# A change to a kernel

A Trainium2 kernel in Tile for eight cores. Each change is traced through the code before it is run; then its result is given, and at the end why.

## The inputs

From the reference program:

~~~python
kernel_name = 'mk_conv_attn_hybrid_d2_conv_nhwc512_r2_d53e91'
~~~

The reference program's inputs, by name, type and shape, before any split over the cores:

~~~text
x: bfloat16 [4, 32, 32, 256]
L0_conv_W_theta: bfloat16 [256, 32]
L0_conv_b_theta: bfloat16 [32]
L0_conv_W_phi: bfloat16 [256, 32]
L0_conv_b_phi: bfloat16 [32]
L0_conv_W_g: bfloat16 [256, 32]
L0_conv_b_g: bfloat16 [32]
L0_conv_W_out: bfloat16 [32, 256]
L0_conv_b_out: bfloat16 [256]
L1_attn_w_qkv: bfloat16 [768, 256]
L1_attn_w_out: bfloat16 [256, 256]
L1_attn_b_out: bfloat16 [256]
L1_ffn_W_gate: bfloat16 [256, 16]
L1_ffn_W1: bfloat16 [16, 256, 512]
L1_ffn_W2: bfloat16 [16, 512, 256]
~~~

## The kernel

This version passes the check below. Lines that stand in the diff are not repeated here, as marked.

~~~python
import numpy as np
from concourse import bass, mybir
from concourse.libnrt import PhysicalAddress, get_dma_mask_from_physical, logical_to_physical_core_id
F16 = mybir.dt.float16
F32 = mybir.dt.float32
BF = mybir.dt.bfloat16
I32 = mybir.dt.int32
U32 = mybir.dt.uint32
AF = mybir.ActivationFunctionType
OP = mybir.AluOpType
AX = mybir.AxisListType
ET = mybir.EngineType
TB = 128
NOVF = 7
SCR = 1152
NCOL = SCR + TB
def input_shard_spec():
    return {"x": (("core_a", "core_b"), None, None, None)}
def _consts():
    c16 = np.zeros((128, 304), np.float16)
    c16[:, 0:128] = np.eye(128)
    c16[:, 128:256] = np.triu(np.ones((128, 128)), 1)
    for p in range(128):
        c16[p, 256 + p // 8] = 0.125
    c16[:, 272:288] = np.arange(16)
    c16[:, 288:296] = np.arange(128)[:, None] + 128 * np.arange(8)[None, :]
    return c16
def _peer(arm, r):
    dst = logical_to_physical_core_id(arm.logical - arm.logical % 8 + r, arm.node_id_4)
    pa = PhysicalAddress.from_phys(dst)
    return {"pid": pa.pnc, "routing_id": pa.rid, "dma_engine_mask": get_dma_mask_from_physical(arm.pa.phys, dst)}
def kernel(tc, ins, outs):
    nc = tc.nc
    T, A, V, G = nc.tensor, nc.scalar, nc.vector, nc.gpsimd
    import ml_dtypes
    c16_d = nc.inline_tensor(_consts(), name="c16_d")
    idb_d = nc.inline_tensor(np.eye(128).astype(ml_dtypes.bfloat16), name="idb_d")
    iota_d = nc.inline_tensor(np.tile(2 * np.arange(1024), (128, 1)).astype(np.float16), name="iota_d")
    o7_d = nc.inline_tensor(np.repeat(np.arange(NOVF), 16)[None, :].astype(np.float32), name="o7_d")
    pid = nc.partition_id([ET.SP])
    hb = pid % 2
    ob = 1 - hb
    with (
        tc.sbuf_pool(name="sb", bufs=1) as sb,
        tc.sbuf_pool(name="wk", bufs=2) as wk,
        tc.psum_pool(name="pu", bufs=2) as pu,
        tc.psum_pool(name="pg", bufs=4) as pg,
    ):
        def unit():
            return pu.tile([128, 2, 512], F32, name="u")
        def gbank(dt=F32):
            return pg.tile([128, 512 if dt == F32 else 1024], dt, name="g", tag="g")
        sx = sb.tile([128, 1152], F16, name="sx")
# ... lines 54 to 63 stand in the diff
            nc.sync.dma_start(out=x[:, 4 * i:4 * i + 4], in_=x_d[bass.ds(r0, 512)].rearrange("(j p) c -> p j c", p=128))
        wtp = sb.tile([128, 3, 2, 32], BF, name="wtp")
        bcol = sb.tile([128, 3], BF, name="bcol")
        for i, n in enumerate(("theta", "phi", "g")):
            nc.scalar.dma_start(out=wtp[:, i], in_=ins[f"L0_conv_W_{n}"].rearrange("(k p) f -> p k f", p=128))
        for i, n in enumerate(("theta", "phi")):
            nc.scalar.dma_start(out=bcol[:, i:i + 1], in_=ins[f"L0_conv_b_{n}"][None, :, None].to_broadcast([4, 32, 1]))
        c16 = sb.tile([128, 304], F16, name="c16")
        nc.sync.dma_start(out=c16[:], in_=c16_d[:, :])
        idh, tri, avg, io16, sid = c16[:, 0:128], c16[:, 128:256], c16[:, 256:272], c16[:, 272:288], c16[:, 288:296]
        wo0 = sb.tile([33, 256], BF, name="wo0")
        nc.sync.dma_start(out=bcol[0:32, 2:3], in_=ins["L0_conv_b_g"][:, None])
        nc.sync.dma_start(out=wo0[0:32], in_=ins["L0_conv_W_out"][:, :])
        nc.sync.dma_start(out=wo0[32:33], in_=ins["L0_conv_b_out"][None, :])
        wr = sb.tile([128, 5, 256], BF, name="wr")
        for i, r0 in enumerate((hb * 128, ob * 128, 256 + hb * 128, 256 + ob * 128, 512 + hb * 128)):
            nc.sync.dma_start(out=wr[:, i], in_=ins["L1_attn_w_qkv"][bass.ds(r0, 128)])
        wor = sb.tile([128, 2, 2, 128], BF, name="wor")
        for i, r0 in enumerate((hb * 128, ob * 128)):
            nc.sync.dma_start(out=wor[:, :, i], in_=ins["L1_attn_w_out"][:, bass.ds(r0, 128)].rearrange("(k p) c -> p k c", p=128))
        bo1 = sb.tile([1, 256], BF, name="bo1")
        nc.sync.dma_start(out=bo1[:], in_=ins["L1_attn_b_out"][None, :])
        wg = sb.tile([128, 2, 16], BF, name="wg")
        nc.sync.dma_start(out=wg[:], in_=ins["L1_ffn_W_gate"].rearrange("(k p) e -> p k e", p=128))
        iota = sb.tile([128, 1024], F16, name="iota")
        o7 = sb.tile([1, NOVF, 16], F32, name="o7")
        nc.sync.dma_start(out=iota[:], in_=iota_d[:, :])
        nc.sync.dma_start(out=o7[:], in_=o7_d.rearrange("a (i e) -> a i e", e=16))
        W1 = sb.tile([128, 16, 2, 512], BF, name="W1")
        W2 = sb.tile([128, 16, 4, 256], BF, name="W2")
        for q4 in range(4):
            nc.sync.dma_start(out=W1[:, 4 * q4:4 * q4 + 4], in_=ins["L1_ffn_W1"][4 * q4:4 * q4 + 4].rearrange("e (k p) h -> p e k h", p=128))
            nc.sync.dma_start(out=W2[:, 4 * q4:4 * q4 + 4], in_=ins["L1_ffn_W2"][4 * q4:4 * q4 + 4].rearrange("e (k p) h -> p e k h", p=128))
        ones = sb.tile([128, 128], F16, name="ones")
        V.memset(ones[:], 1.0)
        onesb = sb.tile([1, 128], BF, name="onesb")
        G.memset(onesb[:], 1.0)
        epsc = sb.tile([128, 1], F32, name="epsc")
# ... lines 102 to 112 stand in the diff
        for k in range(2):
            for j in range(4):
                T.transpose(p[:, (4 * k + j) * 128:(4 * k + j + 1) * 128], x[:, half * 4 + j, k * 128:(k + 1) * 128], idb[:])
        V.tensor_copy(xT[:, 0, half * 512:(half + 1) * 512], p[:, 0:512])
        A.copy(xT[:, 1, half * 512:(half + 1) * 512], p[:, 512:1024])
    wrep = sb.tile([128, 2, 2, 4, 32], BF, name="wrep")
    for i in range(2):
        V.tensor_copy(wrep[:, i], wtp[:, i, :, None, :].to_broadcast([128, 2, 4, 32]))
    bf32 = sb.tile([128, 2], F32, name="bf32")
    V.tensor_copy(bf32[:], bcol[:, 0:2])
    th = sb.tile([128, 512], F16, name="th")
    ph = sb.tile([128, 1024], F16, name="ph")
    for i, half in ((0, 0), (1, 0), (1, 1)):
        p = gbank()
        for k in range(2):
            T.matmul(p[:], lhsT=wrep[:, i, k].rearrange("p r f -> p (r f)"), rhs=xT[:, k, half * 512:half * 512 + 512], start=k == 0, stop=k == 1)
        dst = (th if i == 0 else ph)[:, half * 512:half * 512 + 512]
        if half == 0 and i == 1:
            V.tensor_scalar(dst, p[:], bf32[:, i:i + 1], None, OP.add)
        else:
            A.activation(dst, p[:], AF.Identity, bias=bf32[:, i:i + 1])
    ga = sb.tile([128, 8, 33], F16, name="ga")
    G.memset(ga[:, :, 32:33], 1.0)
    p = gbank()
    for c in range(8):
        for k in range(2):
            T.matmul(p[:, c * 32:c * 32 + 32], lhsT=xT[:, k, c * 128:c * 128 + 128], rhs=wtp[:, 2, k], start=k == 0, stop=k == 1)
    A.copy(ga[:, :, 0:32], p[:, 0:256].rearrange("p (c f) -> p c f", f=32))
    bgl = sb.tile([32, 33], BF, name="bgl")
    G.memset(bgl[:], 0.0)
    G.tensor_copy(bgl[:, 32:33], bcol[0:32, 2:3])
    wa = sb.tile([33, 257], F16, name="wa")
    G.memset(wa[0:32, 256:257], 0.0)
    G.memset(wa[32:33, 256:257], 1.0)
    G.tensor_copy(wa[0:32, 0:256], wo0[0:32])
    p = gbank()
    T.matmul(p[0:33, 0:256], lhsT=bgl[:], rhs=wo0[0:32], start=True, stop=True)
    V.tensor_tensor(wa[32:33, 0:256], p[32:33, 0:256], wo0[32:33], OP.add)
# ... lines 151 to 157 stand in the diff
        st = wk.tile([128, 6], F32, name="st", bufs=4)
        V.bn_stats(st[:], src[:, c])
        V.bn_aggr(mv[:, c], st[:])
# ... lines 161 to 171 stand in the diff
        for j in range(2):
            r = 32 * ((2 * c + j) % 4)
            T.matmul(u[:, j], lhsT=th[r:r + 32, c * 128:c * 128 + 128], rhs=ph[r:r + 32, j * 512:j * 512 + 512], start=True, stop=True)
        nm = wk.tile([128, 1], F32, name="nm", bufs=4)
        V.reduce_max(nm[:], u[:], AX.XY, negate=True)
        es[c] = e = wk.tile([128, 8, 128], F16, name="e0", bufs=3)
        A.activation(e[:].rearrange("p m n -> p (m n)"), u[:].rearrange("p j n -> p (j n)"), AF.Exp, bias=nm[:])
    def turn(c):
        p = gbank(F16)
        for m in range(8):
            T.transpose(p[:, m * 128:m * 128 + 128], es[c][:, m], idh)
        ts[c] = eT = wk.tile([128, 8, 128], F16, name="eT", bufs=3)
        return p, eT
# ... lines 185 to 203 stand in the diff
            T.transpose(pT[:, k * 128:k * 128 + 128], xn[:, c, k * 128:k * 128 + 128], idh)
        for k in range(2):
# ... lines 206 to 233 stand in the diff
        p = gbank()
        for k in range(2):
            T.matmul(p[:], lhsT=wT[:, g, k], rhs=xnT[:, k], start=k == 0, stop=k == 1)
        A.activation(q[:, g], p[:], AF.Copy, scale=SC)
    ql = sb.tile([128, 128], F16, name="ql")
    kl = sb.tile([128, 2, 128], F16, name="kl")
    for half, (act, lm) in enumerate(((xnT, xlT), (pxnT, pxlT))):
        p = gbank()
        for i, w in enumerate((0, 2, 3)):
            for k in range(2):
                T.matmul(p[:, i * 64:i * 64 + 64], lhsT=wT[:, w, k], rhs=lm[:, k], start=k == 0, stop=k == 1)
        hs = slice(half * 64, half * 64 + 64)
        A.activation(ql[:, hs], p[:, 0:64], AF.Copy, scale=SC)
        V.tensor_copy(kl[:, 0, hs], p[:, 64:128])
        V.tensor_copy(kl[:, 1, 64 - half * 64:128 - half * 64], p[:, 128:192])
        p = gbank()
        for k in range(2):
            T.matmul(p[:], lhsT=wT[:, 2, k], rhs=act[:, k], start=k == 0, stop=k == 1)
        A.copy(kT[:, half * 512:half * 512 + 512], p[:])
        p = gbank()
        for c4 in range(4):
# ... lines 255 to 260 stand in the diff
    E2 = sb.tile([128, 4, 128], F32, name="E2")
    s2 = sb.tile([128, 4], F32, name="s2")
    for pr in range(2):
        u = unit()
        for j in range(2):
            r = 32 * (2 * pr + j)
            T.matmul(u[:, j, 0:128], lhsT=ql[r:r + 32], rhs=kl[r:r + 32, 0], start=True, stop=True)
        nm = wk.tile([128, 2], F32, name="nm2")
        V.reduce_max(nm[:], u[:, :, 0:128], AX.X, negate=True)
# ... lines 270 to 300 stand in the diff
        u = unit()
        r = 32 * h
        for j in range(2):
            T.matmul(u[:, j], lhsT=ql[r:r + 32], rhs=kT[r:r + 32, j * 512:j * 512 + 512], start=True, stop=True)
        nm = wk.tile([128, 1], F32, name="nm", bufs=4)
# ... lines 306 to 312 stand in the diff
    def k3_v(h):
        p = gbank()
        for c in range(8):
            T.matmul(p[:, 0:33], lhsT=ts[h][:, c], rhs=va[:, c, h], start=c == 0, stop=c == 7)
# ... lines 317 to 380 stand in the diff
    def l1_out(c):
        p = gbank()
        T.matmul(p[:, 0:256], lhsT=onesb[:], rhs=bo1[:], start=True, stop=False)
        for g in range(2):
            T.matmul(p[:, 0:256], lhsT=aT[:, g, c * 128:c * 128 + 128], rhs=woT[:, g].rearrange("p k c -> p (k c)"), start=False, stop=g == 1)
# ... lines 386 to 392 stand in the diff
            T.transpose(pT[:, k * 128:k * 128 + 128], xn2[:, c, k * 128:k * 128 + 128], idh)
        A.copy(xn2T[:, :, c * 128:c * 128 + 128], pT.rearrange("p (k n) -> p k n", k=2))
        ts[c] = p
    def l1_logits(c):
        p = ts[c]
        for k in range(2):
            T.matmul(p[:, 128:144], lhsT=xn2T[:, k, c * 128:c * 128 + 128], rhs=wg[:, k], start=k == 0, stop=k == 1)
# ... lines 400 to 406 stand in the diff
    for kk in range(2):
        V.tensor_tensor(oh[:, kk], io16[:, None, :].to_broadcast([128, 4, 16]), idxf[:, :, kk:kk + 1].to_broadcast([128, 4, 16]), OP.is_equal)
    M = sb.tile([128, 4, 16], F16, name="M")
    V.tensor_tensor(M[:], oh[:, 0], oh[:, 1], OP.add)
    p = gbank()
    for c in range(4):
        T.matmul(p[:, 64:80], lhsT=ones[:], rhs=M[:, c], start=c == 0, stop=c == 3)
    for c in range(4):
        for c2 in range(c):
            T.matmul(p[:, c * 16:c * 16 + 16], lhsT=ones[:], rhs=M[:, c2], start=c2 == 0, stop=False)
        T.matmul(p[:, c * 16:c * 16 + 16], lhsT=tri, rhs=M[:, c], start=c == 0, stop=True)
    cnt = sb.tile([128, 17], F32, name="cnt")
    V.memset(cnt[:, 0:1], 0.0)
    V.tensor_copy(cnt[:, 1:17], p[:, 64:80])
    inc_ = sb.tile([128, 17], F32, name="incl")
    V.tensor_tensor_scan(inc_[:], cnt[:], cnt[:], 0.0, OP.add, OP.bypass)
    off = inc_[:, 0:16]
    base = sb.tile([128, 4, 16], F32, name="base")
    V.tensor_tensor(base[:], p[:, 0:64].rearrange("p (c e) -> p c e", c=4), off[:, None, :].to_broadcast([128, 4, 16]), OP.add)
    tmp = sb.tile([128, 2, 4, 16], F32, name="tmp")
    V.tensor_tensor(tmp[:], base[:, None].to_broadcast([128, 2, 4, 16]), oh[:], OP.mult)
    pos = sb.tile([128, 2, 4], F32, name="pos")
    V.reduce_sum(pos[:], tmp[:], AX.X)
    psn = sb.tile([128, 4], F32, name="psn")
    V.scalar_tensor_tensor(psn[:], pos[:, 0], -1.0, pos[:, 1], OP.mult, OP.subtract)
    pdf = sb.tile([128, 4], F32, name="pdf")
    V.tensor_tensor(pdf[:], pos[:, 0], pos[:, 1], OP.subtract)
    V.scalar_tensor_tensor(pdf[:], pdf[:], -1.0, pdf[:], OP.mult, OP.max)
    V.tensor_scalar(pos[:], pos[:], 2.0, None, OP.mult)
    rint = sb.tile([1, 17 + 2 * NOVF], I32, name="rint")
    V.tensor_copy(rint[:, 0:16], off[0:1])
    P = sb.tile([128, 4, 1024], F16, name="P", tag="p8")
    for c in range(4):
        pa = wk.tile([128, 1024], F16, name="pa", tag="e0", bufs=3)
        if c % 2:
            A.activation(pa[:], iota[:], AF.Abs, bias=psn[:, c:c + 1])
            V.tensor_scalar(P[:, c], pa[:], pdf[:, c:c + 1], None, OP.is_equal)
        else:
            V.tensor_scalar(P[:, c], iota[:], pos[:, 0, c:c + 1], None, OP.is_equal)
            V.tensor_scalar(pa[:], iota[:], pos[:, 1, c:c + 1], None, OP.is_equal)
            V.tensor_tensor(P[:, c], P[:, c], pa[:], OP.add)
    xs = sb.tile([128, 2, NCOL], F16, name="xs")
    ys = sb.tile([128, 2, NCOL], F16, name="ys")
    G.memset(xs[:, :, 1024:NCOL], 0.0)
    us = [unit(), unit()]
    for c in range(4):
        for half in range(2):
            for k in range(2):
                T.matmul(us[half][:, k], lhsT=xn2[:, c, k * 128:k * 128 + 128], rhs=P[:, c, half * 512:half * 512 + 512], start=c == 0, stop=c == 3)
    A.copy(xs[:, :, 0:512], us[0][:])
    V.tensor_copy(xs[:, :, 512:1024], us[1][:])
    dl = sb.tile([128, 4, 16], F32, name="dl")
    V.tensor_tensor(dl[:], lg[:], m8[:, :, 0:1].to_broadcast([128, 4, 16]), OP.subtract)
    ex = sb.tile([128, 4, 16], F32, name="ex")
    A.activation(ex[:], dl[:], AF.Exp)
    sm = sb.tile([128, 4], F32, name="sm")
    V.reduce_sum(sm[:], ex[:], AX.X)
    V.reciprocal(sm[:], sm[:])
    V.tensor_tensor(ex[:], ex[:], M[:], OP.mult)
    Gt = sb.tile([128, 4, 16], F16, name="Gt")
    V.tensor_tensor(Gt[:], ex[:], sm[:, :, None].to_broadcast([128, 4, 16]), OP.mult)
    B8 = [128, 8, 16]
    Es = sb.tile(B8, F32, name="Es")
    El = sb.tile(B8, F32, name="El")
    V.tensor_tensor(Es[:], sid[:, :, None].to_broadcast(B8), off[:, None, :].to_broadcast(B8), OP.is_ge)
    V.tensor_tensor(El[:], sid[:, :, None].to_broadcast(B8), inc_[:, None, 1:17].to_broadcast(B8), OP.is_ge)
    V.tensor_tensor(Es[:], Es[:], El[:], OP.subtract)
    c1 = cnt[0:1, 1:17]
    ov = sb.tile([1, 16], F32, name="ov")
    ov2 = sb.tile([1, 16], F32, name="ov2")
    V.tensor_scalar(ov[:], c1, 128.5, None, OP.is_gt)
    for th_ in (256.5, 384.5):
        V.tensor_scalar(ov2[:], c1, th_, None, OP.is_gt)
        V.tensor_tensor(ov[:], ov[:], ov2[:], OP.add)
    oi = sb.tile([1, 16], F32, name="oi")
    V.tensor_tensor_scan(oi[:], ov[:], ov[:], 0.0, OP.add, OP.bypass)
    ox = sb.tile([1, 16], F32, name="ox")
    V.tensor_tensor(ox[:], oi[:], ov[:], OP.subtract)
    B7 = [1, NOVF, 16]
    ge = sb.tile(B7, F32, name="ge")
    V.tensor_tensor(ge[:], o7[:], ox[:, None, :].to_broadcast(B7), OP.is_ge)
    lt = sb.tile(B7, F32, name="lt")
    V.tensor_tensor(lt[:], o7[:], oi[:, None, :].to_broadcast(B7), OP.is_lt)
    sel = sb.tile(B7, F32, name="sel")
    V.tensor_tensor(sel[:], ge[:], lt[:], OP.mult)
    sA = sb.tile(B7, F32, name="sA")
    V.tensor_tensor(sA[:], o7[:], ox[:, None, :].to_broadcast(B7), OP.subtract)
    V.tensor_scalar(sA[:], sA[:], 128.0, 128.0, OP.mult, OP.add)
    cm = sb.tile([1, 16], F32, name="cm")
    V.tensor_scalar(cm[:], c1, -128.0, None, OP.add)
    V.tensor_tensor(sA[:], sA[:], cm[:, None, :].to_broadcast(B7), OP.min)
    V.tensor_tensor(sA[:], sA[:], off[0:1, None, :].to_broadcast(B7), OP.add)
    V.tensor_tensor(sA[:], sA[:], sel[:], OP.mult)
    se = sb.tile(B7, F32, name="se")
    V.tensor_tensor(se[:], sel[:], io16[0:1, None, :].to_broadcast(B7), OP.mult)
    ri = sb.tile([1, 1 + 2 * NOVF], F32, name="ri")
    V.tensor_copy(ri[:, 0:1], oi[:, 15:16])
    V.reduce_sum(ri[:, 1:1 + NOVF], sA[:], AX.X)
    V.reduce_sum(ri[:, 1 + NOVF:], se[:], AX.X)
    V.tensor_copy(rint[:, 16:], ri[:])
    def vload(ap, **kw):
# ... lines 508 to 521 stand in the diff
        y = gbank()
        for dc in range(2):
            for k in range(4):
# ... lines 525 to 534 stand in the diff
            c = e - 1
            p = unit()[:].rearrange("p a b -> p (a b)").bitcast(F16)[:, 0:1024]
            for s in range(8):
                T.transpose(p[:, s * 128:s * 128 + 128], P[:, c, s * 128:s * 128 + 128], idh)
            V.tensor_copy(PT[:, :, c * 128:c * 128 + 128], p.rearrange("p (s t) -> p s t", s=8))
        elif e == 5:
            u = unit()[:, 0]
            for s in range(8):
                for c in range(4):
# ... lines 544 to 561 stand in the diff
            s = 4 * s4 + i
            for k in range(2):
                T.transpose(p[:, (2 * i + k) * 128:(2 * i + k + 1) * 128], ys[:, k, s * 128:s * 128 + 128], idh)
            if s % 2:
# ... lines 566 to 592 stand in the diff
~~~

## The check

Each version is built for the chip and then run in the instruction-level simulator with its race detector on. The run must end, and the outputs must be finite and agree with the reference within bounds. A version can fail by a data race, a semaphore race, a deadlock, NaN or inf, wrong values, a read of memory that it has not written, or a refusal by the build. The simulator fills memory that was never written with NaN and refuses most reads of bytes that still belong to an earlier tile. Tile gives a tile its slot at its first write; tiles of one tag take their slots in the order in which the code first writes them, while other ready work may be reordered; a deadlock over slots is found when the kernel is built. The race detector takes semaphore waits and drains, with what follows from them, as order. Queue order serves between TensorE's matmuls and transposes, except in the row-tile case below; on another engine it does not order a compute instruction's write after an earlier compute instruction's read, whatever the distance. It also counts as data races, when nothing orders them, two engines on one PSUM bank and 32-partition quadrant, reads included; two matmuls from different row tiles of one tiling mode into one bank and quadrant; and two Pool instructions in which different Q7 cores both read or both write the same 16 partitions, the cores being counted from each operand's start partition. A wait on an engine's compute instruction covers its earlier compute instructions. Most reads of SBUF or PSUM bytes last written under another tensor's name are refused, padding included.

## Change 1, to the kernel above

~~~diff
--- before.py
+++ after.py
@@ -54,10 +54,10 @@
         rx = sb.tile([128, 1152], F16, name="rx")
         Z = sb.tile([128, 4, 32], F16, name="Z")
         Zp = sb.tile([128, 4, 32], F16, name="Zp")
-        every = sb.tile([128, 7, 2, 512], BF, name="every")
+        every = sb.tile([128, 7, 1024], BF, name="every")
         A.preload_act_table_set("natural_log_exp_and_others")
         x_d = ins["x"][0].rearrange("h w c -> (h w) c")
-        x = sb.tile([128, 8, 256], BF, name="x")
+        x = sb.tile([128, 8, 256], BF, name="x", tag="xx")
         idb = sb.tile([128, 128], BF, name="idb")
         nc.gpsimd.dma_start(out=idb[:], in_=idb_d[:, :])
         for i, r0 in enumerate((hb * 512, ob * 512)):
@@ -102,11 +102,11 @@
         V.memset(epsc[:], 1e-5)
         V.memset(every[:, 0:4], 0.0)
         G.memset(every[:, 4:7], 0.0)
-        with tc.collective(replica_groups=[list(range(8))], shared_outs=[rx[:], Zp[:], every[:]], sems=4) as cc:
+        with tc.collective(replica_groups=[list(range(8))], shared_outs=[rx[:], Zp[:], every[:]], sems=9) as cc:
             _body(**locals())
 def _body(tc, nc, T, A, V, G, cc, outs, sb, wk, unit, gbank, sx, rx, Z, Zp, every, x, idb, wtp, bcol, idh, tri, avg, io16, sid,
           wo0, wr, wor, bo1, wg, iota, o7, W1, W2, ones, onesb, epsc, **_):
-    s_x, s_z, s_o0, s_o1 = cc.sems
+    s_x, s_z, *s_o = cc.sems
     xT = sb.tile([128, 2, 1024], BF, name="xT", tag="x4")
     for half in range(2):
         p = gbank(BF)
@@ -151,7 +151,7 @@
     t = sb.tile([128, 4, 256], F32, name="t")
     mv = sb.tile([128, 4, 2], F32, name="mv")
     rstd = sb.tile([128, 4], F32, name="rstd")
-    xn = sb.tile([128, 4, 256], F16, name="xn")
+    xn = sb.tile([128, 4, 256], F16, name="xn", tag="n2")
     xnT = sx[:, 0:1024].rearrange("p (k n) -> p k n", k=2)
     xlT = sx[:, 1024:1152].rearrange("p (k n) -> p k n", k=2)
     def ln_stats(src, mv, rstd, c):
@@ -161,11 +161,9 @@
         lv = wk.tile([128, 1], F32, name="lv", bufs=4)
         A.activation(lv[:], mv[:, c, 1:2], AF.Ln, bias=epsc[:])
         A.activation(rstd[:, c:c + 1], lv[:], AF.Exp, scale=-0.5)
-    def pipeline(stages, n):
-        for step in range(n + len(stages) - 1):
-            for i in reversed(range(len(stages))):
-                if 0 <= step - i < n:
-                    stages[i](step - i)
+    def run(order, **stages):
+        for w in order.split():
+            stages[w[:-1]](int(w[-1]))
     es, ts = {}, {}
     def l0_scores(c):
         u = unit()
@@ -185,19 +183,21 @@
     def l0_turn(c):
         p, eT = turn(c)
         A.copy(eT[:].rearrange("p m n -> p (m n)"), p[:])
-    def l0_out(c):
-        p = gbank()
+    def l0_pv(c):
+        es[c] = p = gbank()
         for m in range(8):
             T.matmul(p[0:33, 0:128], lhsT=ga[:, m], rhs=ts[c][:, m], start=m == 0, stop=m == 7)
-        oT = wk.tile([33, 128], F16, name="oT")
+        ts[c] = oT = wk.tile([33, 128], F16, name="oT", bufs=3)
         V.tensor_copy(oT[:], p[0:33, 0:128])
+    def l0_out(c):
+        p, oT = es[c], ts[c]
         T.matmul(p[:, 128:385], lhsT=oT[:], rhs=wa[:], start=True, stop=True)
         rc = wk.tile([128, 1], F32, name="rc")
         V.reciprocal(rc[:], p[:, 384:385])
         V.scalar_tensor_tensor(t[:, c], p[:, 128:384], rc[:], x[:, c], OP.mult, OP.add)
         ln_stats(t, mv, rstd, c)
     def l0_norm(c):
-        G.tensor_scalar(xn[:, c], t[:, c], mv[:, c, 0:1], rstd[:, c:c + 1], OP.subtract, OP.mult)
+        V.tensor_scalar(xn[:, c], t[:, c], mv[:, c, 0:1], rstd[:, c:c + 1], OP.subtract, OP.mult)
         p = gbank()
         pT = p[:, 0:128].bitcast(F16)
         for k in range(2):
@@ -206,28 +206,31 @@
             T.matmul(p[:, 128 + k * 16:144 + k * 16], lhsT=xn[:, c, k * 128:k * 128 + 128], rhs=avg, start=True, stop=True)
         A.copy(xnT[:, :, c * 128:c * 128 + 128], pT.rearrange("p (k n) -> p k n", k=2))
         V.tensor_copy(xlT[:, :, c * 16:c * 16 + 16], p[:, 128:160].rearrange("p (k n) -> p k n", k=2))
-    pipeline([l0_scores, l0_turn, l0_out, l0_norm], 4)
+    wT = sb.tile([128, 5, 2, 128], BF, name="wT")
+    woT = sb.tile([128, 2, 2, 128], BF, name="woT")
+    def weights(j):
+        p = gbank(BF)
+        if j < 2:
+            i0, n = ((0, 4), (4, 1))[j]
+            for i in range(n):
+                for k in range(2):
+                    T.transpose(p[:, (i * 2 + k) * 128:(i * 2 + k + 1) * 128], wr[:, i0 + i, k * 128:(k + 1) * 128], idb[:])
+            A.copy(wT[:, i0:i0 + n].rearrange("p i k c -> p (i k c)"), p[:, 0:n * 256])
+        else:
+            for g in range(2):
+                for k in range(2):
+                    T.transpose(p[:, (g * 2 + k) * 128:(g * 2 + k + 1) * 128], wor[:, k, g], idb[:])
+            A.copy(woT[:].rearrange("p i k c -> p (i k c)"), p[:, 0:512])
+    run("s0 s1 t0 s2 t1 p0 s3 t2 o0 p1 t3 o1 p2 n0 o2 p3 n1 o3 w0 n2 w1 n3",
+        s=l0_scores, t=l0_turn, p=l0_pv, o=l0_out, n=l0_norm, w=weights)
     for arm in tc.SwitchCoreId([ET.Pool], n=128):
         cc.remote_dma(rx[:], sx[:], remote_sem=s_x, **_peer(arm, arm.logical % 8 ^ 1))
     cc.wait_inc(s_x, 16, acquire=[rx[:]])
     pxnT = rx[:, 0:1024].rearrange("p (k n) -> p k n", k=2)
     pxlT = rx[:, 1024:1152].rearrange("p (k n) -> p k n", k=2)
-    wT = sb.tile([128, 5, 2, 128], BF, name="wT")
-    for i0, n in ((0, 4), (4, 1)):
-        p = gbank(BF)
-        for i in range(n):
-            for k in range(2):
-                T.transpose(p[:, (i * 2 + k) * 128:(i * 2 + k + 1) * 128], wr[:, i0 + i, k * 128:(k + 1) * 128], idb[:])
-        A.copy(wT[:, i0:i0 + n].rearrange("p i k c -> p (i k c)"), p[:, 0:n * 256])
-    woT = sb.tile([128, 2, 2, 128], BF, name="woT")
-    p = gbank(BF)
-    for g in range(2):
-        for k in range(2):
-            T.transpose(p[:, (g * 2 + k) * 128:(g * 2 + k + 1) * 128], wor[:, k, g], idb[:])
-    A.copy(woT[:].rearrange("p i k c -> p (i k c)"), p[:, 0:512])
     SC = 32 ** -0.5
-    q = sb.tile([128, 2, 512], F16, name="q")
-    kT = sb.tile([128, 1024], F16, name="kT")
+    q = sb.tile([128, 2, 512], F16, name="q", tag="q2")
+    kT = sb.tile([128, 1024], F16, name="kT", tag="k2")
     va = sb.tile([128, 8, 4, 33], F16, name="va")
     G.memset(va[:, :, :, 32:33], 1.0)
     for g in range(2):
@@ -255,6 +258,7 @@
             for k in range(2):
                 T.matmul(p[:, c4 * 128:c4 * 128 + 128], lhsT=act[:, k, c4 * 128:c4 * 128 + 128], rhs=wT[:, 4, k], start=k == 0, stop=k == 1)
         V.tensor_copy(va[:, half * 4:half * 4 + 4, :, 0:32], p[:].rearrange("p (c h f) -> p c h f", c=4, h=4))
+    weights(2)
     A2 = sb.tile([128, 4, 128], F16, name="A2")
     AT2 = sb.tile([128, 4, 128], F16, name="AT2")
     ic = sb.tile([128, 4], F32, name="ic")
@@ -270,31 +274,31 @@
         for j in range(2):
             h = 2 * pr + j
             A.activation(E2[:, h], u[:, j, 0:128], AF.Exp, bias=nm[:, j:j + 1], accum_out=s2[:, h:h + 1])
-    r2 = sb.tile([128, 4], F32, name="r2")
-    V.reciprocal(r2[:], s2[:])
-    V.tensor_tensor(A2[:], E2[:], r2[:, :, None].to_broadcast([128, 4, 128]), OP.mult)
-    p = gbank(F16)
-    for h in range(4):
-        T.transpose(p[:, h * 128:h * 128 + 128], A2[:, h], idh)
-    V.tensor_copy(AT2[:], p[:, 0:512].rearrange("p (h c) -> p h c", h=4))
-    p = gbank()
-    T.matmul(p[:], lhsT=ones[:], rhs=A2[:].rearrange("p h c -> p (h c)"), start=True, stop=True)
-    n1 = sb.tile([128, 4], F32, name="n1")
-    V.reduce_max(n1[:], p[:].rearrange("p (h c) -> p h c", h=4), AX.X)
-    V.reciprocal(ic[:], n1[:])
     S = []
-    p = gbank()
-    for h in range(4):
-        T.matmul(p[:, h * 128:h * 128 + 128], lhsT=AT2[:, h], rhs=AT2[:, h], start=True, stop=True)
-    S0 = sb.tile([128, 4, 128], F16, name="S0")
-    V.tensor_tensor(S0[:], p[:].rearrange("p (h c) -> p h c", h=4), ic[:, :, None].to_broadcast([128, 4, 128]), OP.mult)
-    S.append(S0)
-    def s_step():
-        p = gbank()
+    def a2(_):
+        r2 = sb.tile([128, 4], F32, name="r2")
+        V.reciprocal(r2[:], s2[:])
+        V.tensor_tensor(A2[:], E2[:], r2[:, :, None].to_broadcast([128, 4, 128]), OP.mult)
+        p = gbank(F16)
         for h in range(4):
-            T.matmul(p[:, h * 128:h * 128 + 128], lhsT=S[-1][:, h], rhs=S[-1][:, h], start=True, stop=True)
-        Sn = sb.tile([128, 4, 128], F16, name=f"S{len(S)}")
-        V.scalar_tensor_tensor(Sn[:], S[-1][:], 2.0, p[:].rearrange("p (h c) -> p h c", h=4), OP.mult, OP.subtract)
+            T.transpose(p[:, h * 128:h * 128 + 128], A2[:, h], idh)
+        V.tensor_copy(AT2[:], p[:, 0:512].rearrange("p (h c) -> p h c", h=4))
+        p = gbank()
+        T.matmul(p[:], lhsT=ones[:], rhs=A2[:].rearrange("p h c -> p (h c)"), start=True, stop=True)
+        n1 = sb.tile([128, 4], F32, name="n1")
+        V.reduce_max(n1[:], p[:].rearrange("p (h c) -> p h c", h=4), AX.X)
+        V.reciprocal(ic[:], n1[:])
+    def s_step(i):
+        p = gbank()
+        a = S[-1] if i else AT2
+        for h in range(4):
+            T.matmul(p[:, h * 128:h * 128 + 128], lhsT=a[:, h], rhs=a[:, h], start=True, stop=True)
+        Sn = sb.tile([128, 4, 128], F16, name=f"S{i}")
+        pv = p[:].rearrange("p (h c) -> p h c", h=4)
+        if i:
+            V.scalar_tensor_tensor(Sn[:], a[:], 2.0, pv, OP.mult, OP.subtract)
+        else:
+            V.tensor_tensor(Sn[:], pv, ic[:, :, None].to_broadcast([128, 4, 128]), OP.mult)
         S.append(Sn)
     Wc = sb.tile([128, 4, 32], F16, name="Wc0")
     def k3_scores(h):
@@ -306,7 +310,6 @@
         V.reduce_max(nm[:], u[:], AX.XY, negate=True)
         es[h] = e = wk.tile([128, 8, 128], F16, name="e0", bufs=3)
         A.activation(e[:].rearrange("p m n -> p (m n)"), u[:].rearrange("p j n -> p (j n)"), AF.Exp, bias=nm[:])
-        s_step()
     def k3_turn(h):
         p, eT = turn(h)
         A.copy(eT[:].rearrange("p m n -> p (m n)"), p[:])
@@ -317,64 +320,69 @@
         r3 = wk.tile([128, 1], F32, name="r3")
         V.reciprocal(r3[:], p[:, 32:33])
         V.tensor_scalar(Wc[:, h], p[:, 0:32], r3[:], None, OP.mult)
-    pipeline([k3_scores, k3_turn, k3_v], 4)
-    s_step()
-    for i in range(6):
+    Ws = [Wc]
+    def w_step(i):
         p = gbank()
         for h in range(4):
-            T.matmul(p[:, h * 32:h * 32 + 32], lhsT=S[i][:, h], rhs=Wc[:, h], start=True, stop=True)
-        Wn = sb.tile([128, 4, 32], F16, name=f"Wc{i + 1}")
-        V.scalar_tensor_tensor(Wn[:], Wc[:], 2.0, p[:, 0:128].rearrange("p (h c) -> p h c", h=4), OP.mult, OP.subtract)
-        Wc = Wn
-    p = gbank()
-    for h in range(4):
-        T.matmul(p[:, h * 32:h * 32 + 32], lhsT=A2[:, h], rhs=Wc[:, h], start=True, stop=True)
-    V.tensor_tensor(Z[:], p[:, 0:128].rearrange("p (h c) -> p h c", h=4), ic[:, :, None].to_broadcast([128, 4, 32]), OP.mult)
+            T.matmul(p[:, h * 32:h * 32 + 32], lhsT=(S[i] if i < 6 else A2)[:, h], rhs=Ws[-1][:, h], start=True, stop=True)
+        pv = p[:, 0:128].rearrange("p (h c) -> p h c", h=4)
+        if i < 6:
+            Wn = sb.tile([128, 4, 32], F16, name=f"Wc{i + 1}")
+            V.scalar_tensor_tensor(Wn[:], Ws[-1][:], 2.0, pv, OP.mult, OP.subtract)
+            Ws.append(Wn)
+        else:
+            V.tensor_tensor(Z[:], pv, ic[:, :, None].to_broadcast([128, 4, 32]), OP.mult)
     e1 = sb.tile([128, 2, 4, 512], F16, name="e1", tag="p8")
     NM1 = sb.tile([128, 2, 4, 4, 32], F16, name="NM1")
     G.memset(NM1[:], 0.0)
     nmT1 = sb.tile([128, 2, 512], F16, name="nmT1")
-    for g in range(2):
-        for pr in range(2):
-            u = unit()
-            for j in range(2):
-                r = 32 * (2 * pr + j)
-                for c in range(4):
-                    T.matmul(u[:, j, c * 128:c * 128 + 128], lhsT=q[r:r + 32, g, c * 128:c * 128 + 128], rhs=kl[r:r + 32, g], start=True, stop=True)
-            V.reduce_max(NM1[:, g, :, 2 * pr:2 * pr + 2, 0].rearrange("p c h -> p h c"), u[:].rearrange("p j (c m) -> p j c m", c=4), AX.X, negate=True)
+    rs = sb.tile([128, 2, 512], F32, name="rs", tag="x4")
+    def k1_max(i):
+        g, pr = divmod(i, 2)
+        u = unit()
+        for j in range(2):
+            r = 32 * (2 * pr + j)
+            for c in range(4):
+                T.matmul(u[:, j, c * 128:c * 128 + 128], lhsT=q[r:r + 32, g, c * 128:c * 128 + 128], rhs=kl[r:r + 32, g], start=True, stop=True)
+        V.reduce_max(NM1[:, g, :, 2 * pr:2 * pr + 2, 0].rearrange("p c h -> p h c"), u[:].rearrange("p j (c m) -> p j c m", c=4), AX.X, negate=True)
+    def k1_nm(g):
         p = gbank(F16)
         for c in range(4):
             T.transpose(p[:, c * 128:c * 128 + 128], NM1[:, g, c].rearrange("p h f -> p (h f)"), idh)
-        V.tensor_copy(nmT1[:, g], p[:, 0:512])
-        for pr in range(2):
-            u = unit()
-            for j in range(2):
-                r = 32 * (2 * pr + j)
-                T.matmul(u[:, j], lhsT=kl[r:r + 32, g], rhs=q[r:r + 32, g], start=True, stop=False)
-                T.matmul(u[:, j], lhsT=ones[r:r + 32, :], rhs=nmT1[r:r + 32, g], start=False, stop=True)
-            A.activation(e1[:, g, 2 * pr:2 * pr + 2], u[:], AF.Exp)
-    rs = sb.tile([128, 2, 512], F32, name="rs", tag="x4")
-    for g in range(2):
+        A.copy(nmT1[:, g], p[:, 0:512])
+    def k1_exp(i):
+        g, pr = divmod(i, 2)
+        u = unit()
+        for j in range(2):
+            r = 32 * (2 * pr + j)
+            T.matmul(u[:, j], lhsT=kl[r:r + 32, g], rhs=q[r:r + 32, g], start=True, stop=False)
+            T.matmul(u[:, j], lhsT=ones[r:r + 32, :], rhs=nmT1[r:r + 32, g], start=False, stop=True)
+        A.activation(e1[:, g, 2 * pr:2 * pr + 2], u[:], AF.Exp)
+    def k1_sum(g):
         p = gbank()
         for h in range(4):
             T.matmul(p[32 * h:32 * h + 32], lhsT=ones[:, 0:32], rhs=e1[:, g, h], start=True, stop=True)
         ls = wk.tile([128, 512], F32, name="ls", bufs=1)
         A.activation(ls[:], p[:], AF.Ln)
         A.activation(rs[:, g], ls[:], AF.Exp, scale=-1.0)
+    run("c0 c1 a0 t0 c2 s0 t1 v0 c3 s1 t2 v1 s2 t3 v2 s3 m0 v3 s4 m1 s5 "
+        "w0 n0 w1 w2 e0 w3 w4 e1 w5 w6 m2 m3",
+        c=k3_scores, a=a2, s=s_step, t=k3_turn, v=k3_v, w=w_step, m=k1_max, n=k1_nm, e=k1_exp)
     for arm in tc.SwitchCoreId([ET.Pool], n=128):
         cc.remote_dma(Zp[:], Z[:], remote_sem=s_z, **_peer(arm, arm.logical % 8 ^ 1))
     cc.wait_inc(s_z, 16, acquire=[Zp[:]])
     aT = sb.tile([128, 2, 512], F16, name="aT")
-    for g in range(2):
+    def k1_z(g):
         p = gbank()
         for h in range(4):
             T.matmul(p[32 * h:32 * h + 32], lhsT=(Z, Zp)[g][:, h], rhs=e1[:, g, h], start=True, stop=True)
         V.tensor_tensor(aT[:, g], p[:], rs[:, g], OP.mult)
+    run("n1 e2 d0 e3 z0 d1 z1", n=k1_nm, e=k1_exp, d=k1_sum, z=k1_z)
     t2 = sb.tile([128, 4, 256], F32, name="t2")
     mv2 = sb.tile([128, 4, 2], F32, name="mv2")
     rstd2 = sb.tile([128, 4], F32, name="rstd2")
-    xn2 = sb.tile([128, 4, 256], F16, name="xn2")
-    xn2T = sb.tile([128, 2, 512], F16, name="xn2T")
+    xn2 = sb.tile([128, 4, 256], F16, name="xn2", tag="n2")
+    xn2T = sb.tile([128, 2, 512], F16, name="xn2T", tag="k2")
     lg = sb.tile([128, 4, 16], F32, name="lgt")
     m8 = sb.tile([128, 4, 8], F32, name="m8")
     i8 = sb.tile([128, 4, 8], U32, name="i8")
@@ -386,7 +394,7 @@
         V.tensor_tensor(t2[:, c], p[:, 0:256], t[:, c], OP.add)
         ln_stats(t2, mv2, rstd2, c)
     def l1_norm(c):
-        G.tensor_scalar(xn2[:, c], t2[:, c], mv2[:, c, 0:1], rstd2[:, c:c + 1], OP.subtract, OP.mult)
+        V.tensor_scalar(xn2[:, c], t2[:, c], mv2[:, c, 0:1], rstd2[:, c:c + 1], OP.subtract, OP.mult)
         p = gbank()
         pT = p[:, 0:128].bitcast(F16)
         for k in range(2):
@@ -400,7 +408,7 @@
         A.copy(lg[:, c], p[:, 128:144])
         V.max(m8[:, c], lg[:, c])
         V.max_index(i8[:, c], m8[:, c], lg[:, c])
-    pipeline([l1_out, l1_norm, l1_logits], 4)
+    run("o0 o1 n0 o2 n1 g0 o3 n2 g1 n3 g2 g3", o=l1_out, n=l1_norm, g=l1_logits)
     idxf = sb.tile([128, 4, 2], F16, name="idxf")
     V.tensor_copy(idxf[:], i8[:, :, 0:2])
     oh = sb.tile([128, 2, 4, 16], F16, name="oh")
@@ -508,14 +516,18 @@
         return nc.values_load_multi_w_load_instructions(ap, skip_runtime_bounds_check_because="offsets are sums of counts that add to 1024", **kw)[1]
     PT = sb.tile([128, 8, 512], F16, name="PT")
     gs = sb.tile([128, 8], F32, name="gs")
-    W1s = sb.tile([128, 2, 512], BF, name="W1s")
-    W2s = sb.tile([128, 4, 256], BF, name="W2s")
-    def ffn1(w, o):
+    W1s = [sb.tile([128, 2, 512], BF, name=f"W1s{i}") for i in range(2)]
+    W2s = [sb.tile([128, 4, 256], BF, name=f"W2s{i}") for i in range(2)]
+    def fetch(i):
+        V.tensor_copy(W1s[i % 2][:], W1[:, bass.ds(exq[i], 1)].rearrange("p a k h -> p (a k) h"))
+        V.tensor_copy(W2s[i % 2][:], W2[:, bass.ds(exq[i], 1)].rearrange("p a k h -> p (a k) h"))
+    hov = [sb.tile([128, 4, TB], F16, name=f"hov{i}") for i in range(2)]
+    def ffn1(w, o, h=None):
         u = gbank()
         for hc in range(4):
             for k in range(2):
                 T.matmul(u[:, hc * 128:hc * 128 + 128], lhsT=w[:, k, hc * 128:hc * 128 + 128], rhs=xs[:, k, bass.ds(o, TB)], start=k == 0, stop=k == 1)
-        h = wk.tile([128, 4, TB], F16, name="h")
+        h = h or wk.tile([128, 4, TB], F16, name="h")
         A.activation(h[:], u[:].rearrange("p (c n) -> p c n", c=4), AF.Gelu)
         return h
     def ffn2(w, o, h):
@@ -525,10 +537,12 @@
                 T.matmul(y[:, dc * 128:dc * 128 + 128], lhsT=w[:, k, dc * 128:dc * 128 + 128], rhs=h[:, k], start=k == 0, stop=k == 3)
         V.tensor_copy(ys[:, :, bass.ds(o, TB)], y[:, 0:256].rearrange("p (k n) -> p k n", k=2))
     offp = vload(rint[0:1, 0:16], engines=[ET.PE, ET.DVE], min_val=0, max_val=1024)
+    (nov,) = vload(rint[0:1, 16:17], min_val=0, max_val=NOVF)
+    stp = vload(rint[0:1, 17:17 + NOVF], engines=[ET.PE, ET.DVE], min_val=0, max_val=1024)
+    exq = vload(rint[0:1, 17 + NOVF:], engines=[ET.DVE], min_val=0, max_val=15)
     hs = {}
-    for e in range(17):
-        if e < 16:
-            hs[e] = ffn1(W1[:, e], offp[e])
+    for e in range(16):
+        hs[e] = ffn1(W1[:, e], offp[e])
         if e:
             ffn2(W2[:, e - 1], offp[e - 1], hs.pop(e - 1))
         if 1 <= e <= 4:
@@ -544,18 +558,22 @@
                     T.matmul(u[:, s * 16:s * 16 + 16], lhsT=P[:, c, s * 128:s * 128 + 128], rhs=Gt[:, c], start=c == 0, stop=c == 3)
             V.tensor_tensor(Es[:], Es[:], u[:, 0:128].rearrange("p (s e) -> p s e", s=8), OP.mult)
             V.reduce_sum(gs[:], Es[:], AX.X)
-    (nov,) = vload(rint[0:1, 16:17], min_val=0, max_val=NOVF)
-    stp = vload(rint[0:1, 17:17 + NOVF], engines=[ET.PE, ET.DVE], min_val=0, max_val=1024)
-    exq = vload(rint[0:1, 17 + NOVF:], engines=[ET.DVE], min_val=0, max_val=15)
-    def overflow(i):
-        if i < NOVF:
-            with tc.If(nov > i):
-                V.tensor_copy(W1s[:], W1[:, bass.ds(exq[i], 1)].rearrange("p a k h -> p (a k) h"))
-                V.tensor_copy(W2s[:], W2[:, bass.ds(exq[i], 1)].rearrange("p a k h -> p (a k) h"))
-                ffn2(W2s, stp[i], ffn1(W1s, stp[i]))
-                overflow(i + 1)
-    overflow(0)
-    ysl = sb.tile([128, 8, 256], F16, name="ysl")
+        elif e in (9, 11):
+            fetch((e - 9) // 2)
+    def overflow(i, w2, o, h):
+        if i == NOVF:
+            ffn2(w2, o, h)
+            return
+        with tc.If(nov > i) as c:
+            if i >= 2:
+                fetch(i)
+            h2 = ffn1(W1s[i % 2], stp[i], hov[i % 2])
+            ffn2(w2, o, h)
+            overflow(i + 1, W2s[i % 2], stp[i], h2)
+        with c.Else():
+            ffn2(w2, o, h)
+    overflow(0, W2[:, 15], offp[15], hs.pop(15))
+    ysl = sb.tile([128, 8, 256], F16, name="ysl", tag="xx")
     for s4 in range(2):
         p = gbank(F16)
         for i in range(4):
@@ -566,27 +584,24 @@
                 A.activation(ysl[:, s], p[:, i * 256:i * 256 + 256], AF.Copy, scale=gs[:, s:s + 1])
             else:
                 V.tensor_scalar(ysl[:, s], p[:, i * 256:i * 256 + 256], gs[:, s:s + 1], None, OP.mult)
-    oc = sb.tile([128, 2, 512], BF, name="oc")
+    oc = sb.tile([128, 1024], BF, name="oc", tag="q2")
     acc = [unit(), unit()]
     for s in range(6):
         for c in range(4):
             T.matmul(acc[c // 2][:, c % 2, 0:256], lhsT=PT[:, s, c * 128:c * 128 + 128], rhs=ysl[:, s], start=s == 0, stop=False)
     o_d = outs[0].rearrange("b h w c -> (b h w) c").rearrange("(r j p) c -> p r j c", p=128, j=4)
-    for piece in range(2):
-        for c2 in range(2):
-            c = 2 * piece + c2
-            p = acc[piece][:, c2]
-            for s in (6, 7):
-                T.matmul(p[:, 0:256], lhsT=PT[:, s, c * 128:c * 128 + 128], rhs=ysl[:, s], start=False, stop=s == 7)
-            V.tensor_tensor(oc[:, piece, c2 * 256:c2 * 256 + 256], p[:, 0:256], t2[:, c], OP.add)
-        so = (s_o0, s_o1)[piece]
-        for arm in tc.SwitchCoreId([ET.Pool], n=512):
-            r = arm.logical % 8
-            if r:
-                cc.remote_dma(every[:, r - 1, piece], oc[:, piece], remote_sem=so, **_peer(arm, 0))
-            else:
-                cc.wait_inc(so, 3 * 16 + 4 * 8, acquire=[every[:, :, piece]])
-        for r in range(8):
-            eng = nc.sync if r % 2 == 0 or piece == 0 else nc.scalar
-            src = oc[:, piece] if r == 0 else every[:, r - 1, piece]
-            eng.dma_start(out=o_d[:, r, 2 * piece:2 * piece + 2], in_=src.rearrange("p (j c) -> p j c", j=2))
+    for c in range(4):
+        p = acc[c // 2][:, c % 2, 0:256]
+        for s in (6, 7):
+            T.matmul(p, lhsT=PT[:, s, c * 128:c * 128 + 128], rhs=ysl[:, s], start=False, stop=s == 7)
+        V.tensor_tensor(oc[:, c * 256:c * 256 + 256], p, t2[:, c], OP.add)
+    for arm in tc.SwitchCoreId([ET.Pool], n=512):
+        r = arm.logical % 8
+        if r:
+            cc.remote_dma(every[:, r - 1], oc[:], remote_sem=s_o[r - 1], **_peer(arm, 0))
+        else:
+            for k in range(7):
+                cc.wait_inc(s_o[k], 16 if k < 3 else 8, acquire=[every[:, k]])
+    for r, eng in ((0, nc.sync), (1, nc.sync), (2, nc.scalar), (3, nc.sync), (4, nc.scalar), (5, nc.sync), (6, nc.scalar), (7, nc.sync)):
+        src = every[:, r - 1] if r else oc[:]
+        eng.dma_start(out=o_d[:, r], in_=src.rearrange("p (j c) -> p j c", j=4))
~~~

### Trace

1. Hunks in order.
- `every` becomes [128,7,1024], `x` gets tag "xx", and `sems` goes from 4 to 9.
- `s_o` becomes a list, and `xn` gets tag "n2".
- `pipeline` becomes `run`. `l0_out` splits into `l0_pv` and `l0_out`, and `oT` gets bufs=3.
- The normalisations move from G to V, and `weights` becomes a function.
- `q`/`kT` get tags "q2"/"k2".
- `a2`, `s_step`, `w_step` and the `k1_*` functions are reordered by strings.
- `xn2`/`xn2T` share tags, and l1 gets its own order string.
- `W1s`/`W2s` double, and `hov` and `fetch` are new. Register loads move ahead of the expert loop, and the overflow gets If/Else.
- `ysl` and `oc` share tags, and the output is sent in one piece on seven semaphores.

2. Shared tags in `sb` (bufs=1): does a second tile meet live bytes?
- "xx": `x` is 8·256·2 = 4096 B and was last read by `scalar_tensor_tensor(t[:, c], ..., x[:, c], ...)` in l0_out. `ysl`, also 4096 B, is first written after the experts. All eight `ysl[:, s]` are written before the combine reads them.
- "n2": `xn` ends at its l0_norm matmuls, and `xn2` starts in l1_norm.
- "k2": `kT` is last read by k3_scores, and `xn2T` comes later.
- - "q2": `q` is last read by e3, and `oc` is written in the last `for c in range(4)` loop.
- "x4": `rs` is first written at d0, after the last printed `xT` reads.
No first write depends on itself, and each new tile is fully written under its own name.

3. Space. The additions are one more W1s (2048 B), one more W2s (2048 B), two hov of 1024 B each, and about 256 B for oT. The shared tags save 4096+2048+2048+2048 B. The total falls.

4. L0 order "s0 s1 t0 s2 t1 p0 s3 t2 o0 p1 t3 o1 p2 n0 o2 p3 n1 o3 w0 n2 w1 n3". Tag "e0" has three slots: s3 needs e(0) free, and t0 stands before s3. eT has three: t3 needs eT(0) free, and p0 stands before t3. oT has three: p3 needs oT(0), and o0 has run.
Is `es[c]` overwritten too early by `es[c] = p = gbank()`? turn(c) reads the old value before p(c) in every case, and `ts[c] = oT` follows the eight matmuls. The gbank writes run t0 t1 p0 t2 p1 t3 p2 n0 p3 n1 w0 n2 w1 n3. A p bank is held only to its o; at p1, p0 is finished by o0. At most two or three are live of four, so no slot cycle forms.

5. Bank of l0_pv and l0_out. The o matmul writes `p[:, 128:385]` with start=True in the bank whose columns 0:128 hold the earlier sum. The Trainium skill's PSUM page says the first flag clears written-bits, not data. `oT` was already copied by V, and the o matmul needs that copy. Closed.

6. Weights. `weights(0)` uses i0=0, n=4: eight transposes fill 1024 BF columns, exactly one bank. `weights(1)` uses 4,1. `weights(2)` takes the else branch and fills `woT` before l1_out. `wT` is first read at the `q` matmuls, after both.

7. k3 order "c0 c1 a0 t0 c2 s0 t1 v0 c3 s1 t2 v1 s2 t3 v2 s3 m0 v3 s4 m1 s5 w0 ...". a0 writes A2, AT2 and ic; s0 takes AT2 and ic. s1..s5 use `S[-1]`, giving S0..S5, six in all as before. w0..w5 use S[i], and w6 uses A2 and writes Z. All v0..v3 precede w0, so Wc is complete. e0 slot: c3 comes after t0. eT: t3 comes after v0.

8. k1. m0, m1 fill NM1[:,0] before n0, and e0, e1 follow n0. m2, m3 come before n1 in the second string, then e2, d0, e3, z0, d1, z1. d0 needs e1[:,0] only, and d1 comes after e3. z1 reads Zp after `cc.wait_inc(s_z, 16, acquire=[Zp[:]])`.
Could row tiles meet in one bank? In k1_exp each j owns its own bank, and both matmuls use the same r. Slot reuse of a unit waits for its V or A reader, which itself waited for the matmuls. k1_sum writes 32-partition quadrants with full K=128, so these are column tiles. Ordered.

9. Normalisation on V. It reads SBUF `t[:, c]` with two F32 [128,1] scalars and F16 output, all starting at partition 0. The operands are legal and start in one quadrant.

10. L1 order "o0 o1 n0 o2 n1 g0 o3 n2 g1 n3 g2 g3". n's bank is held to g. The most held is n0, n1 around o2 and n1, n2 around o3, with one o bank besides, below four. `ts[c] = p` is set in n before each g.

11. Register loads. `rint[:, 16:]` is 15 wide and fed by ri of 1+2·7 = 15, written before the loads. DVE now has offp 16, nov 1, stp 7 and exq 7: 31 values with overlapping lives. PE has 24. Does that exhaust a register file? The Trainium skill does not say how many registers there are, and no printed line bounds it; this remains a risk, not a finding.

12. Prefetch. fetch(0) at e=9 and fetch(1) at e=11 run even with nov=0. Then sel rows are zero, se sums to 0, and exq = 0, a valid expert. `W1[:, ds(exq,1)]` lies inside 16.

13. Overflow. i=0: If nov>0 computes h2 into hov[0], then ffn2 of expert 15, then recurses; Else runs ffn2 of expert 15. i=1: ffn1 with W1s[1] into hov[1], then ffn2(W2s[0], stp[0], hov[0]). i=2: fetch(2) rewrites W1s[0] and W2s[0], whose readers ended in level 1, while the pending pair is W2s[1], hov[1]. i=6: uses slot 0. i=7: plain ffn2 of the sixth.
Are ys writes still in the order 15, ov0, ov1, ...? Each ffn2 precedes the recursion, so yes. That matters because block 15 of 128 columns may cover overflow rows. Each Else follows its If directly. `h = h or wk.tile(...)` relies on a tile object being true; no printed line contradicts that.

14. Output. Sender r writes every[:, r-1], 1024 wide, and raises s_o[r-1]; each has one sender. The waits are 16,16,16,8,8,8,8, summing to 80 = 3·16+4·8 of the old constant. Is it r=1..3 that give 16? The old total fixes three and four. A die holds four cores, which suits 0..3; the `^1` pair waits on 16 too. The mask function is not printed.
Final DMAs: `o_d[:, r]` is [128,4,256] and src is rearranged to the same. Core 0 acquires every k first; other cores read their own memset zeros. oc is whole before the send.

15. Weighing. No printed line gives a race, slot cycle or stale read. The riskiest new access is the read of every[:, k], closed by `cc.wait_inc(s_o[k], 16 if k < 3 else 8, acquire=[every[:, k]])`. The overlapping register lives and the 16/8 assignment stay as the remaining doubts. The forecast is a pass.

Verdict before the run: it passes the check (chance of passing: 75 in 100).

### Result

The version passed the check.

## Why change 1 passed

A near version deadlocked:

~~~text
concourse.bass_interp.DeadlockException: Deadlock detected!
Tile h_1866 (needed by I-1856, BassTileConditionalBlock from kernel.py::566) is waiting for a slot of tag 'h' (without tag= or offset=, a tile's tag is its name) of pool 'wk' (bufs=2); all of that tag's slots are held by h_1822, h_1844.
If the tiles on a line above must be live at the same time, raise bufs= for their tag or give some of them another tag.
Core 0, ins I-3365, BassTileRelease from test.py::541 deadlocked waiting for instruction I-1874, InstMatmult from kernel.py::536 to complete in instruction I-3365
[cut]
~~~

From that version to this one:

~~~diff
--- before.py
+++ after.py
@@ -522,10 +522,11 @@
         V.tensor_copy(W1s[i % 2][:], W1[:, bass.ds(exq[i], 1)].rearrange("p a k h -> p (a k) h"))
         V.tensor_copy(W2s[i % 2][:], W2[:, bass.ds(exq[i], 1)].rearrange("p a k h -> p (a k) h"))
-    def ffn1(w, o):
+    hov = [sb.tile([128, 4, TB], F16, name=f"hov{i}") for i in range(2)]
+    def ffn1(w, o, h=None):
         u = gbank()
         for hc in range(4):
             for k in range(2):
                 T.matmul(u[:, hc * 128:hc * 128 + 128], lhsT=w[:, k, hc * 128:hc * 128 + 128], rhs=xs[:, k, bass.ds(o, TB)], start=k == 0, stop=k == 1)
-        h = wk.tile([128, 4, TB], F16, name="h")
+        h = h or wk.tile([128, 4, TB], F16, name="h")
         A.activation(h[:], u[:].rearrange("p (c n) -> p c n", c=4), AF.Gelu)
         return h
@@ -567,5 +568,5 @@
             if i >= 2:
                 fetch(i)
-            h2 = ffn1(W1s[i % 2], stp[i])
+            h2 = ffn1(W1s[i % 2], stp[i], hov[i % 2])
             ffn2(w2, o, h)
             overflow(i + 1, W2s[i % 2], stp[i], h2)
~~~

The place where this version could most easily have broken is the nested overflow chain. Each level computes its own hidden tile before the previous one is consumed: `h2 = ffn1(W1s[i % 2], stp[i], hov[i % 2])` stands ahead of `ffn2(w2, o, h)`. That previous `h` is read in the If body and again under `with c.Else():`, where `ffn2(w2, o, h)` repeats. A conditional block is scheduled as one unit, so tiles taken inside it compete with tiles still held from outside.

The line that keeps it right is `h = h or wk.tile([128, 4, TB], F16, name="h")`, together with `hov = [sb.tile([128, 4, TB], F16, name=f"hov{i}") for i in range(2)]`. Overflow levels write two fixed `sb` buffers and draw nothing from tag `h`, which then serves only the sixteen static experts.

The near version called `ffn1(W1s[i % 2], stp[i])`, so every level took a slot of tag `h`. Its message reports that `h_1866`, needed by a conditional block, waits while both slots of pool `wk` are held by `h_1822` and `h_1844`. Those two are likely expert 15's tile and the first overflow level's, with the next level asking for a third; the message does not name the levels. Alternating two fixed buffers is safe because level i+2 rewrites `hov[i % 2]` only after the matmuls of level i+1 have read it.

On a chip. No chip run of this version is shown, and a pass in the simulator leaves that open.

The trace in hindsight. The forecast was right. Step 13 decided it in part: it traced the `hov` alternation correctly, but did not count the slots of tag `h` that the nested blocks would otherwise need, which is the real risk.

Step 13 has one loose phrase: "i=7: plain ffn2 of the sixth". At `i == NOVF` the pending tile is that of level 6 counting from 0, which is the seventh overflow level. Its reason for the order of the `ys` writes does not hold either: block 15 starts at `offp[15]`, so the only overflow tiles that share its columns are expert 15's own, and they write the same values there.

Open doubts settled for the check: the register lives of step 11, the truth value of a tile in step 13, and the counts 16 and 8 in step 14. Step 14's die argument was a guess, since the mask function is not printed.

To carry over. When nested If/Else blocks keep an outer tile live while an inner level computes the next, count the slots of the shared tag over the whole nesting, and check whether the inner tiles come from that tag or from fixed buffers.
